# Scheduling of the next group's piece and XQ loads on the scalar queue of the DLRM/CIN kernel

A Trainium2 kernel in raw Bass, reviewed for correctness before it was run.

## The reference

~~~python
import numpy as np
import jax
import jax.numpy as jnp
def _softmax(x, axis=-1):
    return jax.nn.softmax(x, axis=axis)
def _gelu(x):
    return jax.nn.gelu(x, approximate=True)
def _silu(x):
    return jax.nn.silu(x)
def _sigmoid(x):
    return jax.nn.sigmoid(x)
def _layernorm(x, axis=-1, eps=1e-05):
    m = jnp.mean(x, axis=axis, keepdims=True)
    v = jnp.var(x, axis=axis, keepdims=True)
    return (x - m) / jnp.sqrt(v + eps)
def _scatter_add(tgt, idx, src, axis=0):
    return tgt.at[idx].add(src)
def _segment_sum(src, seg, n):
    return jax.ops.segment_sum(src, seg, n)
kernel_name = 'mk_dlrm_tower_d1_rec_r8_d5b4e5'
def setup_inputs(seed: int=0):
    np.random.seed(seed)
    _w = jnp.asarray
    def _rec_inputs():
        import jax
        import jax.numpy as jnp
        _tk = jax.random.key(seed)
        dense_ctx = jax.random.normal(jax.random.fold_in(_tk, 190), (2048, 16), jnp.float32)
        ids = jnp.stack([jax.random.randint(jax.random.fold_in(_tk, 200 + f), (2048,), 0, v, jnp.int32) for f, v in enumerate([1000, 1000, 1000, 125000, 1000, 125000, 1000, 12500, 1000, 125000, 12500, 12500, 125000, 1000, 12500, 125000, 125000, 12500, 1250, 125000, 1250, 12500, 12500, 1000, 1250, 1250, 1000, 1250, 1000, 1000, 1250, 1000])], axis=1)
        tbl_0 = 0.05 * jax.random.normal(jax.random.fold_in(_tk, 500 + 0), (1000, 32), jnp.float32)
        tbl_1 = 0.05 * jax.random.normal(jax.random.fold_in(_tk, 500 + 1), (1000, 32), jnp.float32)
        tbl_2 = 0.05 * jax.random.normal(jax.random.fold_in(_tk, 500 + 2), (1000, 32), jnp.float32)
        tbl_3 = 0.05 * jax.random.normal(jax.random.fold_in(_tk, 500 + 3), (125000, 32), jnp.float32)
        tbl_4 = 0.05 * jax.random.normal(jax.random.fold_in(_tk, 500 + 4), (1000, 32), jnp.float32)
        tbl_5 = 0.05 * jax.random.normal(jax.random.fold_in(_tk, 500 + 5), (125000, 32), jnp.float32)
        tbl_6 = 0.05 * jax.random.normal(jax.random.fold_in(_tk, 500 + 6), (1000, 32), jnp.float32)
        tbl_7 = 0.05 * jax.random.normal(jax.random.fold_in(_tk, 500 + 7), (12500, 32), jnp.float32)
        tbl_8 = 0.05 * jax.random.normal(jax.random.fold_in(_tk, 500 + 8), (1000, 32), jnp.float32)
        tbl_9 = 0.05 * jax.random.normal(jax.random.fold_in(_tk, 500 + 9), (125000, 32), jnp.float32)
        tbl_10 = 0.05 * jax.random.normal(jax.random.fold_in(_tk, 500 + 10), (12500, 32), jnp.float32)
        tbl_11 = 0.05 * jax.random.normal(jax.random.fold_in(_tk, 500 + 11), (12500, 32), jnp.float32)
        tbl_12 = 0.05 * jax.random.normal(jax.random.fold_in(_tk, 500 + 12), (125000, 32), jnp.float32)
        tbl_13 = 0.05 * jax.random.normal(jax.random.fold_in(_tk, 500 + 13), (1000, 32), jnp.float32)
        tbl_14 = 0.05 * jax.random.normal(jax.random.fold_in(_tk, 500 + 14), (12500, 32), jnp.float32)
        tbl_15 = 0.05 * jax.random.normal(jax.random.fold_in(_tk, 500 + 15), (125000, 32), jnp.float32)
        tbl_16 = 0.05 * jax.random.normal(jax.random.fold_in(_tk, 500 + 16), (125000, 32), jnp.float32)
        tbl_17 = 0.05 * jax.random.normal(jax.random.fold_in(_tk, 500 + 17), (12500, 32), jnp.float32)
        tbl_18 = 0.05 * jax.random.normal(jax.random.fold_in(_tk, 500 + 18), (1250, 32), jnp.float32)
        tbl_19 = 0.05 * jax.random.normal(jax.random.fold_in(_tk, 500 + 19), (125000, 32), jnp.float32)
        tbl_20 = 0.05 * jax.random.normal(jax.random.fold_in(_tk, 500 + 20), (1250, 32), jnp.float32)
        tbl_21 = 0.05 * jax.random.normal(jax.random.fold_in(_tk, 500 + 21), (12500, 32), jnp.float32)
        tbl_22 = 0.05 * jax.random.normal(jax.random.fold_in(_tk, 500 + 22), (12500, 32), jnp.float32)
        tbl_23 = 0.05 * jax.random.normal(jax.random.fold_in(_tk, 500 + 23), (1000, 32), jnp.float32)
        tbl_24 = 0.05 * jax.random.normal(jax.random.fold_in(_tk, 500 + 24), (1250, 32), jnp.float32)
        tbl_25 = 0.05 * jax.random.normal(jax.random.fold_in(_tk, 500 + 25), (1250, 32), jnp.float32)
        tbl_26 = 0.05 * jax.random.normal(jax.random.fold_in(_tk, 500 + 26), (1000, 32), jnp.float32)
        tbl_27 = 0.05 * jax.random.normal(jax.random.fold_in(_tk, 500 + 27), (1250, 32), jnp.float32)
        tbl_28 = 0.05 * jax.random.normal(jax.random.fold_in(_tk, 500 + 28), (1000, 32), jnp.float32)
        tbl_29 = 0.05 * jax.random.normal(jax.random.fold_in(_tk, 500 + 29), (1000, 32), jnp.float32)
        tbl_30 = 0.05 * jax.random.normal(jax.random.fold_in(_tk, 500 + 30), (1250, 32), jnp.float32)
        tbl_31 = 0.05 * jax.random.normal(jax.random.fold_in(_tk, 500 + 31), (1000, 32), jnp.float32)
        _rk = jax.random.fold_in(_tk, 7)
        W_top1 = 0.0830455 * jax.random.normal(jax.random.fold_in(_tk, 801), (145, 512), jnp.float32)
        W_top2 = 0.0441942 * jax.random.normal(jax.random.fold_in(_tk, 802), (512, 256), jnp.float32)
        W_top3 = 0.0625 * jax.random.normal(jax.random.fold_in(_tk, 803), (256, 1), jnp.float32)
        b_top1 = jnp.zeros((512,), jnp.float32)
        b_top2 = jnp.zeros((256,), jnp.float32)
        return (dense_ctx, ids, tbl_0, tbl_1, tbl_2, tbl_3, tbl_4, tbl_5, tbl_6, tbl_7, tbl_8, tbl_9, tbl_10, tbl_11, tbl_12, tbl_13, tbl_14, tbl_15, tbl_16, tbl_17, tbl_18, tbl_19, tbl_20, tbl_21, tbl_22, tbl_23, tbl_24, tbl_25, tbl_26, tbl_27, tbl_28, tbl_29, tbl_30, tbl_31, W_top1, b_top1, W_top2, b_top2, W_top3)
    dense_ctx, ids, tbl_0, tbl_1, tbl_2, tbl_3, tbl_4, tbl_5, tbl_6, tbl_7, tbl_8, tbl_9, tbl_10, tbl_11, tbl_12, tbl_13, tbl_14, tbl_15, tbl_16, tbl_17, tbl_18, tbl_19, tbl_20, tbl_21, tbl_22, tbl_23, tbl_24, tbl_25, tbl_26, tbl_27, tbl_28, tbl_29, tbl_30, tbl_31, W_top1, b_top1, W_top2, b_top2, W_top3 = _rec_inputs()
    def _L0_rec_setup():
        import jax, jax.numpy as jnp
        import numpy as np
        def _cin(x, Ws, bs):
            B, F, D = x.shape
            h = x
            directs = []
            n_layers = len(Ws)
            for i, (W, b) in enumerate(zip(Ws, bs)):
                O = W.shape[0]
                H = h.shape[1]
                z = jnp.einsum('bhd,bmd,ohm->bod', h, x, W.reshape(O, H, F))
                z = jax.nn.relu(z + b[None, :, None])
                if i < n_layers - 1:
                    half = O // 2
                    h, direct = (z[:, :half, :], z[:, half:, :])
                else:
                    direct = z
                directs.append(direct)
            out = jnp.concatenate(directs, axis=1)
            return jnp.sum(out, axis=-1)
        key = jax.random.key(seed)
        ks = jax.random.split(key, 4)
        B, F, D = (256, 32, 32)
        x = jax.random.normal(ks[0], (B, F, D), dtype=jnp.float32)
        W0 = jax.random.normal(ks[1], (128, 32 * F), dtype=jnp.float32) * 0.05
        W1 = jax.random.normal(ks[2], (128, 64 * F), dtype=jnp.float32) * 0.05
        W2 = jax.random.normal(ks[3], (1, 64 * F), dtype=jnp.float32) * 0.05
        return {'x': x, 'W0': W0, 'b0': jnp.zeros((128,), jnp.float32), 'W1': W1, 'b1': jnp.zeros((128,), jnp.float32), 'W2': W2, 'b2': jnp.zeros((1,), jnp.float32)}
    _L0_rec_all = _L0_rec_setup()
    _L0_rec_in = {k: v for k, v in _L0_rec_all.items() if k in ('W0', 'b0', 'W1', 'b1', 'W2', 'b2')}
    del _L0_rec_all
    return {'dense_ctx': dense_ctx, 'ids': ids, 'tbl_0': tbl_0, 'tbl_1': tbl_1, 'tbl_2': tbl_2, 'tbl_3': tbl_3, 'tbl_4': tbl_4, 'tbl_5': tbl_5, 'tbl_6': tbl_6, 'tbl_7': tbl_7, 'tbl_8': tbl_8, 'tbl_9': tbl_9, 'tbl_10': tbl_10, 'tbl_11': tbl_11, 'tbl_12': tbl_12, 'tbl_13': tbl_13, 'tbl_14': tbl_14, 'tbl_15': tbl_15, 'tbl_16': tbl_16, 'tbl_17': tbl_17, 'tbl_18': tbl_18, 'tbl_19': tbl_19, 'tbl_20': tbl_20, 'tbl_21': tbl_21, 'tbl_22': tbl_22, 'tbl_23': tbl_23, 'tbl_24': tbl_24, 'tbl_25': tbl_25, 'tbl_26': tbl_26, 'tbl_27': tbl_27, 'tbl_28': tbl_28, 'tbl_29': tbl_29, 'tbl_30': tbl_30, 'tbl_31': tbl_31, 'W_top1': W_top1, 'b_top1': b_top1, 'W_top2': W_top2, 'b_top2': b_top2, 'W_top3': W_top3, 'L0_rec_W0': _L0_rec_in['W0'], 'L0_rec_b0': _L0_rec_in['b0'], 'L0_rec_W1': _L0_rec_in['W1'], 'L0_rec_b1': _L0_rec_in['b1'], 'L0_rec_W2': _L0_rec_in['W2'], 'L0_rec_b2': _L0_rec_in['b2']}
def reference(dense_ctx, ids, tbl_0, tbl_1, tbl_2, tbl_3, tbl_4, tbl_5, tbl_6, tbl_7, tbl_8, tbl_9, tbl_10, tbl_11, tbl_12, tbl_13, tbl_14, tbl_15, tbl_16, tbl_17, tbl_18, tbl_19, tbl_20, tbl_21, tbl_22, tbl_23, tbl_24, tbl_25, tbl_26, tbl_27, tbl_28, tbl_29, tbl_30, tbl_31, W_top1, b_top1, W_top2, b_top2, W_top3, L0_rec_W0, L0_rec_b0, L0_rec_W1, L0_rec_b1, L0_rec_W2, L0_rec_b2):
    import jax
    import jax.numpy as jnp
    def _L0_rec_ref(x, W0, b0, W1, b1, W2, b2):
        import jax, jax.numpy as jnp
        import numpy as np
        def _cin(x, Ws, bs):
            B, F, D = x.shape
            h = x
            directs = []
            n_layers = len(Ws)
            for i, (W, b) in enumerate(zip(Ws, bs)):
                O = W.shape[0]
                H = h.shape[1]
                z = jnp.einsum('bhd,bmd,ohm->bod', h, x, W.reshape(O, H, F))
                z = jax.nn.relu(z + b[None, :, None])
                if i < n_layers - 1:
                    half = O // 2
                    h, direct = (z[:, :half, :], z[:, half:, :])
                else:
                    direct = z
                directs.append(direct)
            out = jnp.concatenate(directs, axis=1)
            return jnp.sum(out, axis=-1)
        return _cin(x, (W0, W1, W2), (b0, b1, b2))
    e = jnp.stack([tbl_0[ids[:, 0]], tbl_1[ids[:, 1]], tbl_2[ids[:, 2]], tbl_3[ids[:, 3]], tbl_4[ids[:, 4]], tbl_5[ids[:, 5]], tbl_6[ids[:, 6]], tbl_7[ids[:, 7]], tbl_8[ids[:, 8]], tbl_9[ids[:, 9]], tbl_10[ids[:, 10]], tbl_11[ids[:, 11]], tbl_12[ids[:, 12]], tbl_13[ids[:, 13]], tbl_14[ids[:, 14]], tbl_15[ids[:, 15]], tbl_16[ids[:, 16]], tbl_17[ids[:, 17]], tbl_18[ids[:, 18]], tbl_19[ids[:, 19]], tbl_20[ids[:, 20]], tbl_21[ids[:, 21]], tbl_22[ids[:, 22]], tbl_23[ids[:, 23]], tbl_24[ids[:, 24]], tbl_25[ids[:, 25]], tbl_26[ids[:, 26]], tbl_27[ids[:, 27]], tbl_28[ids[:, 28]], tbl_29[ids[:, 29]], tbl_30[ids[:, 30]], tbl_31[ids[:, 31]]], axis=1)
    z = _L0_rec_ref(e, L0_rec_W0, L0_rec_b0, L0_rec_W1, L0_rec_b1, L0_rec_W2, L0_rec_b2)
    z = z.reshape(z.shape[0], -1)
    h = jnp.concatenate([z, dense_ctx], axis=1)
    h = jnp.maximum(h @ W_top1 + b_top1, 0.0)
    h = jnp.maximum(h @ W_top2 + b_top2, 0.0)
    y = h @ W_top3
    return y
_drawn_inputs = setup_inputs
def setup_inputs(seed=0):
    import zlib
    import numpy as np
    out = dict(_drawn_inputs(seed))
    spreads = {'b_top1': (0.0, 2.0),
     'b_top2': (0.0, 0.458),
     'L0_rec_b0': (0.0, 0.1),
     'L0_rec_b1': (0.0, 0.1)}
    factors = {'tbl_0': 8.0,
     'tbl_1': 8.0,
     'tbl_2': 8.0,
     'tbl_3': 8.0,
     'tbl_4': 8.0,
     'tbl_5': 8.0,
     'tbl_6': 8.0,
     'tbl_7': 8.0,
     'tbl_8': 8.0,
     'tbl_9': 8.0,
     'tbl_10': 8.0,
     'tbl_11': 8.0,
     'tbl_12': 8.0,
     'tbl_13': 8.0,
     'tbl_14': 8.0,
     'tbl_15': 8.0,
     'tbl_16': 8.0,
     'tbl_17': 8.0,
     'tbl_18': 8.0,
     'tbl_19': 8.0,
     'tbl_20': 8.0,
     'tbl_21': 8.0,
     'tbl_22': 8.0,
     'tbl_23': 8.0,
     'tbl_24': 8.0,
     'tbl_25': 8.0,
     'tbl_26': 8.0,
     'tbl_27': 8.0,
     'tbl_28': 8.0,
     'tbl_29': 8.0,
     'tbl_30': 8.0,
     'tbl_31': 8.0,
     'L0_rec_W0': 8.0,
     'L0_rec_W1': 3.571,
     'L0_rec_W2': 8.0,
     'dense_ctx': 3.643}
    for name, (base, spread) in spreads.items():
        noise = np.random.default_rng([zlib.crc32(name.encode()), seed]).standard_normal(out[name].shape)
        drawn = base * np.exp(spread * noise) if base else spread * noise
        out[name] = jnp.asarray(drawn.astype(out[name].dtype))
    for name, factor in factors.items():
        out[name] = (out[name] * factor).astype(out[name].dtype)
    return out
~~~

## The kernel before

This version passed the check below.

~~~python
import concourse.bass as bass
from concourse import mybir
from contextlib import ExitStack
F32 = mybir.dt.float32
F32R = mybir.dt.float32r
I32 = mybir.dt.int32
ALU = mybir.AluOpType
ACT = mybir.ActivationFunctionType
AX = mybir.AxisListType
B, F, D = 2048, 32, 32
O = 128
H = O // 2
DENSE, HID1, HID2 = 16, 512, 256
G = B // 128
CH = 8
T = 512
SB = T // D
NQ = G * CH
L0_TILES = 4
L1_TILES = 16
N_SEL = L0_TILES + 1 + L1_TILES
LAG = 5
P_RING, PART_RING, WHOLE_RING, BX_RING = 3, 4, 4, 2
PIECE_DMAS = 2
L0_STREAM = [("L0", 0, "v", True), ("L0", 1, "v", True), ("L0x", 0, "v", True)]
STREAM = [("L0", 0, "v", True), ("L1", 0, "g", False), ("L0", 1, "v", True), ("L1", 1, "g", False),
          ("L0x", 0, "v", True), ("L1", 2, "g", False), ("L1", 3, "v", True), ("L1", 4, "g", False),
          ("L1", 5, "v", True), ("L1", 6, "g", False), ("L1", 7, "v", True)]
LAST_STREAM = [k for k in STREAM if k[0] == "L1"]
WHOLE_TILES = [L0_TILES + 1 + 2 * k[1] + t for k in STREAM if not k[3] for t in range(2)]
NS, N0 = len(STREAM), len(L0_STREAM)
L0X_AT = STREAM.index(L0_STREAM[-1])
AT_Z1 = LAG - 1
AT_Z0 = L0X_AT + LAG
AT_H1LO = 6
AT_DIRECT = 7
AT_V = 7
AT_Q = 9
PEELED = 2
GATHER_C, GATHER_S = 2, 3
LOAD_C = 6
AT_X = 1
AT_XHI = 2
AT_XLO = 4
AT_LOAD = 6
AT_REFILL = 1
def is_made(by):
    return lambda k: k[2] == by
def is_split(k):
    return k[3]
def is_whole(k):
    return not k[3]
class Slot:
    def __init__(self, g, c, s, stream, prologue=False):
        self.kind, self.tile, self.maker, self.split = stream[s]
        before = L0_STREAM[:s + 1] if prologue else L0_STREAM + STREAM * c + stream[:s + 1]
        def count(which):
            return sum(map(which, before))
        def over_groups(which):
            return count(which) if prologue else g * sum(map(which, STREAM * CH)) + count(which)
        self.done = over_groups(bool)
        self.made_v, self.made_g = over_groups(is_made("v")), over_groups(is_made("g"))
        self.parts = over_groups(is_split)
        self.bank = (count(is_made("v")) - 1) % 2
        self.p = (count(is_split) - 1) % P_RING if self.split else (count(is_whole) - 1) % WHOLE_RING
        self.part = (count(is_split) - 1) % PART_RING
        if self.maker == "g":
            n = count(is_made("g"))
            self.bx = (n - 1) % BX_RING
            self.bx_uses = g * (sum(map(is_made("g"), STREAM * CH)) // BX_RING) + (n - 1) // BX_RING + 1
            known = before if isinstance(g, int) and g == 0 else STREAM * 2 + before[N0:]
            at = [i for i, k in enumerate(known) if is_whole(k)]
            self.free = self.done - (at[-1] - at[-1 - WHOLE_RING]) if len(at) > WHOLE_RING else None
            self.bx_free = self.made_g - BX_RING if len(at) > BX_RING else None
        q = CH * g + c
        if self.kind == "L1":
            self.piece, self.q = c, q
        elif prologue:
            self.piece, self.q, self.group = 0, 0, 0
        else:
            self.piece, self.q = (c + 1) % CH, q + 1
            self.group = g + (c + 1) // CH
assert all(sum(map(which, STREAM)) * CH % ring == 0
           for which, ring in ((is_split, P_RING), (is_split, PART_RING), (is_whole, WHOLE_RING),
                               (is_made("g"), BX_RING), (is_made("v"), 2)))
assert all(not (k[2] == "g" and (k[3] or k[0] != "L1")) for k in STREAM)
MADE_V, MADE_G = sum(map(is_made("v"), STREAM)), sum(map(is_made("g"), STREAM))
def slots_of(g, c, last=False):
    stream = LAST_STREAM if last else STREAM
    return [Slot(g, c, s, stream) for s in range(len(stream))]
def prologue_slots():
    return [Slot(0, 0, s, L0_STREAM, prologue=True) for s in range(N0)]
def back(g, c, s, k, slots):
    if s >= k:
        return slots[s - k]
    if c == 0 and isinstance(g, int) and g == 0:
        return None
    return slots_of(g - 1 if c == 0 else g, (c - 1) % CH)[s - k]
def build(nc, tables, dense_ctx, ids, W_top1, b_top1, W_top2, b_top2, W_top3, W0, b0, W1, b1, W2, b2,
          sel_c, ident_c, ones_c, out):
    ctx = ExitStack()
    with ctx:
        def sb(name, shape, dt=F32):
            return ctx.enter_context(nc.sbuf_tensor(name, shape, dt))
        def ps(name, shape):
            return ctx.enter_context(nc.psum_tensor(name, shape, F32))
        def sem(name):
            return ctx.enter_context(nc.semaphore(name))
        idx = sb("idx", [128, F], I32)
        rows = sb("rows", [128, F * D])
        X = sb("X", [128, 2 * T])
        Xparts = sb("Xparts", [128, 2, 2 * T], F32R)
        S = sb("S", [128, CH, T], F32R)
        xrep = sb("xrep", [128, CH, T])
        XQ = sb("XQ", [128, 2, T])
        BX = sb("BX", [128, BX_RING, 2, T])
        P = sb("P", [128, P_RING, 2, T])
        Pw = sb("Pw", [128, WHOLE_RING, 2, T])
        Phi = sb("Phi", [128, PART_RING, 2, T], F32R)
        Plo = sb("Plo", [128, PART_RING, 2, T], F32R)
        outs = sb("outs", [128, 4, T])
        hdup = outs[:, 0:2, :]
        direct = outs[:, 2:4, :]
        h1f = sb("h1f", [H, T])
        h1 = sb("h1", [128, T], F32R)
        Qp = sb("Qp", [128, T])
        Qt = sb("Qt", [128, T])
        z2s = sb("z2s", [128, G * 2, SB])
        feat = sb("feat", [128, 4, G * 2 * SB])
        Sel = sb("Sel", [128, N_SEL, 128], F32R)
        Whi = sb("Whi", [128, N_SEL, 128], F32R)
        Wlo = sb("Wlo", [128, N_SEL, 128], F32R)
        Wf = sb("Wf", [128, len(WHOLE_TILES), 128])
        w2f = sb("w2f", [128, F])
        W2p = sb("W2p", [128, 2, 4, 128], F32R)
        ident = sb("ident", [128, 128])
        ones4 = sb("ones4", [128, 4])
        b0t, b1t, b2t = sb("b0t", [128, 1]), sb("b1t", [128, 1]), sb("b2t", [128, 1])
        bt1, bt2 = sb("bt1", [128, 4]), sb("bt2", [128, 2])
        wt1 = sb("wt1", [128, HID1])
        wta = sb("wta", [36, 4, HID1])
        wt2 = sb("wt2", [128, 4, HID2])
        wt3 = sb("wt3", [128, 2, 1])
        dense = sb("dense", [128, G, DENSE])
        w1s = Pw[:, 0:2, :, :].rearrange("p r t n -> p (r t n)")
        w1p = Pw[:, 2:4, :, :].rearrange("p r t n -> p (r t n)")
        flat = xrep[:, :, :].rearrange("p c n -> p (c n)")
        selF = flat[:, 0:N_SEL * 128]
        w0s = flat[:, 3072:4096]
        ws = P[:, 0, :, :].rearrange("p t n -> p (t n)")[:, 0:5 * 128].rearrange("p (k n) -> p k n", k=5)
        z2r = Qt
        aux = outs[0:36, :, :]
        hid1 = Pw[:, :, :, :].rearrange("p (e r) t n -> p e (r t) n", e=2)
        hid2 = xrep[:, 0:4, :].rearrange("p (e m) n -> p e m n", e=2)
        y = xrep[0:1, 4:8, :]
        pB = ps("pB", [128, 2, 2, T])
        pz0 = ps("pz0", [128, T])
        pz1 = ps("pz1", [128, 2, T])
        pV = ps("pV", [128, T])
        setup_w = sem("setup_w")
        setup_c = sem("setup_c")
        idx_loaded = sem("idx_loaded")
        gathered = sem("gathered")
        zeroed = sem("zeroed")
        w1_laid = sem("w1_laid")
        ws_zero = sem("ws_zero")
        ws_laid = sem("ws_laid")
        w_turned = sem("w_turned")
        w_hi = sem("w_hi")
        w_lo = sem("w_lo")
        sel_ready = sem("sel_ready")
        x_ready = sem("x_ready")
        xhi_ready = sem("xhi_ready")
        xlo_ready = sem("xlo_ready")
        piece_loaded = [sem(f"piece_loaded{c}") for c in range(CH)]
        xq_loaded = [sem(f"xq_loaded{h}") for h in range(2)]
        bcast_ready = sem("bcast_ready")
        made_v = sem("made_v")
        made_g = sem("made_g")
        bx_loaded = [sem(f"bx_loaded{r}") for r in range(BX_RING)]
        hi_ready = sem("hi_ready")
        lo_ready = sem("lo_ready")
        main_done = sem("main_done")
        h0_ready = sem("h0_ready")
        z0_read = sem("z0_read")
        h1_ready = sem("h1_ready")
        h1lo_ready = sem("h1lo_ready")
        z1_read = sem("z1_read")
        direct_used = sem("direct_used")
        v_done = sem("v_done")
        q_done = sem("q_done")
        qt_done = sem("qt_done")
        z2_sum = sem("z2_sum")
        z2_relu = sem("z2_relu")
        z2_row = sem("z2_row")
        dense_turned = sem("dense_turned")
        aux_ready = sem("aux_ready")
        hid1_done, hid1_act = sem("hid1_done"), sem("hid1_act")
        hid2_done, hid2_act = sem("hid2_done"), sem("hid2_act")
        y_done, y_copied, stored = sem("y_done"), sem("y_copied"), sem("stored")
        ids_g = ids.rearrange("(g p) f -> g p f", p=128)
        block = ctx.enter_context(nc.Block())
        @block.sync
        def _(sp):
            def load_idx(g):
                sp.dma_start(idx[:, :], ids_g[g]).then_inc(idx_loaded, 16)
            def chunk(g, c, load_next, last=False):
                for x in [x for x in slots_of(g, c, last) if x.maker == "g"]:
                    if x.bx_free is not None:
                        sp.wait_ge(made_g, x.bx_free)
                    if x.tile == 0:
                        if load_next and c == GATHER_C:
                            sp.wait_ge(gathered, (g + 1) * (16 * F))
                            load_idx(g + 1)
                        sp.wait_ge(piece_loaded[c], (g + 1) * (16 * PIECE_DMAS))
                    for t in range(2):
                        k = 2 * x.tile + t
                        sp.dma_start(BX[:, x.bx, t, :], xrep[8 * k:8 * k + 8, c, :].unsqueeze(1)
                                     .broadcast_to([8, 16, T])).then_inc(bx_loaded[x.bx], 16)
            load_idx(0)
            sp.dma_start(w0s, W0).then_inc(setup_w, 16)
            sp.dma_start(ident[:, :], ident_c).then_inc(setup_w, 16)
            sp.dma_start(w1s, W1).then_inc(setup_w, 16)
            sp.dma_start(w2f[0:H, :], W2.rearrange("o (h m) -> (o h) m", m=F)).then_inc(setup_w, 16)
            sp.dma_start(w2f[H:128, :], W2.rearrange("o (h m) -> (o h) m", m=F)).then_inc(setup_w, 16)
            sp.dma_start(selF, sel_c).then_inc(setup_w, 16)
            sp.dma_start(b0t[:, :], b0.rearrange("(p o) -> p o", o=1)).then_inc(setup_w, 16)
            sp.dma_start(b1t[:, :], b1.rearrange("(p o) -> p o", o=1)).then_inc(setup_w, 16)
            sp.wait_ge(zeroed, 2)
            sp.dma_start(ones4[:, :], ones_c).then_inc(setup_c, 16)
            sp.dma_start(b2t[:, :], b2.rearrange("(p o) -> p o", o=1).broadcast_to([128, 1])).then_inc(setup_c, 16)
            sp.dma_start(bt1[:, :], b_top1.rearrange("(m p) -> p m", p=128),
                         allow_slow_non_contiguous=True).then_inc(setup_c, 16)
            sp.dma_start(bt2[:, :], b_top2.rearrange("(m p) -> p m", p=128),
                         allow_slow_non_contiguous=True).then_inc(setup_c, 16)
            sp.dma_start(wt1[:, :], W_top1[0:128, :]).then_inc(setup_c, 16)
            for bq in range(4):
                sp.dma_start(wta[0:DENSE, bq, :], W_top1[129:145, :]).then_inc(setup_c, 16)
                sp.dma_start(wta[32 + bq:33 + bq, bq, :], W_top1[128:129, :]).then_inc(setup_c, 16)
            sp.dma_start(wt2[:, :, :], W_top2.rearrange("(k p) n -> p k n", p=128)).then_inc(setup_c, 16)
            sp.dma_start(wt3[:, :, :], W_top3.rearrange("(k p) n -> p k n", p=128),
                         allow_slow_non_contiguous=True).then_inc(setup_c, 16)
            sp.dma_start(dense[:, :, :], dense_ctx.rearrange("(g p) c -> p g c", p=128)).then_inc(setup_c, 16)
            for c in range(PEELED):
                chunk(0, c, False)
            with sp.Fori(0, G - 1) as i:
                for c in range(PEELED, CH):
                    chunk(i, c, True)
                for c in range(PEELED):
                    chunk(i + 1, c, False)
            for c in range(PEELED, CH):
                chunk(G - 1, c, False, last=c == CH - 1)
            for bq in range(4):
                sp.wait_ge(y_copied, bq + 1)
                sp.dma_start(out.rearrange("(g q r) o -> q o g r", q=4, r=32)[bq],
                             y[0:1, bq, :].rearrange("p (g r) -> p g r", r=32)).then_inc(stored, 16)
            sp.wait_ge(stored, 64)
        @block.gpsimd
        def _(pool):
            def gather(f):
                nc.gpsimd.indirect_dma_start(
                    rows[:, f * D:(f + 1) * D], None, tables[f],
                    bass.IndirectOffsetOnAxis(ap=idx[:, f:f + 1], axis=0)).then_inc(gathered, 16)
            def product(x):
                if x.maker != "g":
                    return
                if x.tile == 0:
                    pool.wait_ge(h0_ready, x.q + 1)
                if x.free is not None:
                    pool.wait_ge(main_done, x.free)
                pool.wait_ge(bx_loaded[x.bx], x.bx_uses * 32)
                nc.gpsimd.tensor_tensor(Pw[:, x.p, :, :], BX[:, x.bx, :, :],
                                        hdup[:, x.piece % 2, :].unsqueeze(1).broadcast_to([128, 2, T]),
                                        ALU.mult).then_inc(made_g, 1)
            def chunk(g, c, load_next, last=False):
                for s, x in enumerate(slots_of(g, c, last)):
                    if load_next and c == GATHER_C and s == GATHER_S:
                        pool.wait_ge(idx_loaded, (g + 2) * 16)
                        pool.wait_ge(x_ready, g + 1)
                    product(x)
                    if load_next and GATHER_C <= c < GATHER_C + 4 and GATHER_S <= s < GATHER_S + 8:
                        gather((c - GATHER_C) * 8 + s - GATHER_S)
            pool.wait_ge(idx_loaded, 16)
            for f in range(F):
                gather(f)
            nc.gpsimd.memset(S[64:128, :, :].bitcast(F32), 0.0).then_inc(zeroed, 1)
            nc.gpsimd.memset(wta[:, :, :], 0.0).then_inc(zeroed, 1)
            for c in range(PEELED):
                chunk(0, c, False)
            with pool.Fori(0, G - 1) as i:
                for c in range(PEELED, CH):
                    chunk(i, c, True)
                for c in range(PEELED):
                    chunk(i + 1, c, False)
            for c in range(PEELED, CH):
                chunk(G - 1, c, False, last=c == CH - 1)
        @block.vector
        def _(dve):
            def product(x):
                if x.maker != "v":
                    return
                dve.wait_ge(bcast_ready, x.made_v)
                if x.kind == "L1":
                    dve.wait_ge(h0_ready, x.q + 1)
                    other = hdup[:, x.piece % 2, :]
                else:
                    dve.wait_ge(piece_loaded[x.piece], (x.group + 1) * (16 * PIECE_DMAS))
                    other = xrep[:, x.piece, :]
                if x.kind == "L0x":
                    nc.vector.tensor_tensor(P[:, x.p, 0, :], pB[:, x.bank, 0, :], other,
                                            ALU.mult).then_inc(made_v, 1)
                else:
                    nc.vector.tensor_tensor(P[:, x.p, :, :], pB[:, x.bank, :, :],
                                            other.unsqueeze(1).broadcast_to([128, 2, T]),
                                            ALU.mult).then_inc(made_v, 1)
            def low_part(x):
                if x is None or not x.split:
                    return
                dve.wait_ge(hi_ready, x.parts)
                if x.kind == "L0x":
                    part = Phi[64:128, x.part, 0, :]
                    nc.vector.tensor_tensor(part, P[64:128, x.p, 0, :], part.bitcast(F32),
                                            ALU.subtract).then_inc(lo_ready, 1)
                else:
                    nc.vector.tensor_tensor(Plo[:, x.part, :, :], P[:, x.p, :, :],
                                            Phi[:, x.part, :, :].bitcast(F32), ALU.subtract).then_inc(lo_ready, 1)
            def h1_low(q):
                dve.wait_ge(h1_ready, q)
                nc.vector.tensor_tensor(h1[H:128, :], h1f[:, :], h1[0:H, :].bitcast(F32),
                                        ALU.subtract).then_inc(h1lo_ready, 1)
            def direct_sum(g, c, q):
                dve.wait_ge(z1_read, q)
                nc.vector.tensor_reduce(
                    feat[:, c % 4, bass.ds(g * 32 + (c // 4) * SB, SB)],
                    direct[:, c % 2, :].rearrange("p (b d) -> p b d", d=D), AX.X, ALU.add).then_inc(direct_used, 1)
            def z2_product(g, half, q):
                dve.wait_ge(v_done, q)
                dve.wait_ge(xq_loaded[half], (g + 1) * 16)
                nc.vector.tensor_tensor(Qp[:, :], pV[:, :], XQ[:, half, :], ALU.mult).then_inc(q_done, 1)
            def z2_turn(n):
                dve.wait_ge(q_done, n)
                nc.vector.transpose(Qt[:, :], Qp[:, :]).then_inc(qt_done, 1)
            def z2_reduce(n):
                dve.wait_ge(qt_done, n)
                nc.vector.tensor_reduce(z2s[:, bass.ds(n - 1, 1), :].rearrange("p o b -> p (o b)"),
                                        Qt[:, :].rearrange("p (b m) -> p b m", m=F), AX.X,
                                        ALU.add).then_inc(z2_sum, 1)
            def turn_rows(g):
                dve.wait_ge(gathered, (g + 1) * (16 * F))
                nc.vector.transpose(X[:, :].rearrange("p (b d) -> p d b", d=D),
                                    rows[:, :].rearrange("p (f d) -> p d f", d=D)).then_inc(x_ready, 1)
            def x_low(g):
                dve.wait_ge(xhi_ready, g + 1)
                nc.vector.tensor_tensor(Xparts[:, 1, :], X[:, :], Xparts[:, 0, :].bitcast(F32),
                                        ALU.subtract).then_inc(xlo_ready, 1)
            def chunk(g, c, load_next, last=False):
                q = CH * g + c
                slots = slots_of(g, c, last)
                first = isinstance(g, int) and g == 0 and c == 0
                for s, x in enumerate(slots):
                    product(x)
                    turn = c % 4 == 0 and not first and s == AT_Q + 1
                    n = 2 * g + c // 4
                    if turn:
                        z2_turn(n)
                    low_part(back(g, c, s, 1, slots))
                    if turn:
                        z2_reduce(n)
                    if s == AT_H1LO and not first:
                        h1_low(q)
                    if s == AT_DIRECT and not first:
                        direct_sum(g if c else g - 1, (c - 1) % CH, q)
                    if c % 4 == 0 and not first and s == AT_Q:
                        z2_product(g if c else g - 1, (c // 4 + 1) % 2, q)
                    if load_next and c == LOAD_C and s == AT_X:
                        for k in range(CH):
                            dve.wait_ge(piece_loaded[k], (g + 1) * (16 * PIECE_DMAS))
                        for half in range(2):
                            dve.wait_ge(xq_loaded[half], (g + 1) * 16)
                        turn_rows(g + 1)
                    if load_next and c == LOAD_C and s == AT_XLO:
                        x_low(g + 1)
            nc.vector.memset(ws[:, 4, :], 0.0).then_inc(ws_zero, 1)
            dve.wait_ge(setup_w, 16 * 8)
            dve.wait_ge(ws_zero, 1)
            nc.vector.tensor_copy(ws[:, 0, 0:128:4], w0s[:, 0:1024:33])
            for s in range(1, 16):
                n = F - s
                dst = ws[:, s // 4, s % 4:128:4]
                nc.vector.tensor_tensor(dst[:, 0:n], w0s[:, s:s + 33 * (n - 1) + 1:33],
                                        w0s[:, 32 * s:32 * s + 33 * (n - 1) + 1:33], ALU.add)
                a, b = 1024 - 32 * s, 32 - s
                nc.vector.tensor_tensor(dst[:, n:32], w0s[:, a:a + 33 * (s - 1) + 1:33],
                                        w0s[:, b:b + 33 * (s - 1) + 1:33], ALU.add)
            for r in range(2):
                last = nc.vector.tensor_tensor(ws[:, 4, 64 * r:64 * r + 64:4], w0s[:, 16:16 + 33 * 15 + 1:33],
                                               w0s[:, 512:512 + 33 * 15 + 1:33], ALU.add)
            last.then_inc(ws_laid, 1)
            nc.vector.tensor_copy(w1p.rearrange("p (m h) -> p m h", h=H),
                                  w1s.rearrange("p (h m) -> p m h", m=F)).then_inc(w1_laid, 1)
            nc.vector.tensor_copy(Sel[:, :, :].rearrange("p k n -> p (k n)"), selF).then_inc(sel_ready, 1)
            nc.vector.memset(W2p[:, :, :, :].bitcast(F32), 0.0).then_inc(w_lo, 1)
            dve.wait_ge(w_lo, 1)
            for bq in range(4):
                last = nc.vector.tensor_copy(W2p[:, 0, bq, 32 * bq:32 * bq + 32], w2f[:, :])
            last.then_inc(w_lo, 1)
            dve.wait_ge(w_lo, 2)
            for bq in range(4):
                cols = slice(32 * bq, 32 * bq + 32)
                last = nc.vector.tensor_tensor(W2p[:, 1, bq, cols], w2f[:, :], W2p[:, 0, bq, cols].bitcast(F32),
                                               ALU.subtract)
            last.then_inc(w_lo, 1)
            turn_rows(0)
            dve.wait_ge(w_hi, 4)
            nc.vector.tensor_tensor(Wlo[:, 0:4, :], pz0[:, :].rearrange("p (k n) -> p k n", n=128),
                                    Whi[:, 0:4, :].bitcast(F32), ALU.subtract)
            nc.vector.tensor_tensor(Wlo[:, 4, :], pV[:, 0:128], Whi[:, 4, :].bitcast(F32), ALU.subtract)
            nc.vector.tensor_tensor(Wlo[:, 5:N_SEL, :], pB[:, :, :, :].rearrange("p a t (k n) -> p (a t k) n", n=128),
                                    Whi[:, 5:N_SEL, :].bitcast(F32), ALU.subtract).then_inc(w_lo, 1)
            x_low(0)
            for x in prologue_slots():
                product(x)
                low_part(x)
            for c in range(PEELED):
                chunk(0, c, False)
            with dve.Fori(0, G - 1) as i:
                for c in range(PEELED, CH):
                    chunk(i, c, True)
                for c in range(PEELED):
                    chunk(i + 1, c, False)
            for c in range(PEELED, CH):
                chunk(G - 1, c, False, last=c == CH - 1)
            low_part(slots_of(G - 1, CH - 1, True)[-1])
            h1_low(NQ)
            direct_sum(G - 1, CH - 1, NQ)
            dve.wait_ge(direct_used, NQ)
            nc.vector.memset(aux, 0.0).then_inc(zeroed, 1)
            z2_product(G - 1, 1, NQ)
            z2_turn(2 * G)
            z2_reduce(2 * G)
        @block.scalar
        def _(act):
            def high_part(x):
                if not x.split:
                    return
                act.wait_ge(made_v, x.made_v)
                if x.kind == "L0x":
                    nc.scalar.copy(Phi[:, x.part, 0, :], P[:, x.p, 0, :]).then_inc(hi_ready, 1)
                else:
                    nc.scalar.copy(Phi[:, x.part, :, :], P[:, x.p, :, :]).then_inc(hi_ready, 1)
            def x_high(g):
                act.wait_ge(x_ready, g + 1)
                nc.scalar.copy(Xparts[:, 0, :], X[:, :]).then_inc(xhi_ready, 1)
            def load_piece(c):
                part = slice(32 * (c % 4), 32 * (c % 4) + 32)
                cols = slice(T * (c // 4), T * (c // 4) + T)
                act.dma_start(S[0:64, c, :].bitcast(F32),
                              Xparts[part, :, cols].bitcast(F32)).then_inc(piece_loaded[c], 16)
                act.dma_start(xrep[:, c, :], X[part, cols].unsqueeze(1)
                              .broadcast_to([32, 4, T])).then_inc(piece_loaded[c], 16)
            def load_xq(half):
                act.dma_start(XQ[:, half, :], X[:, half * T:half * T + T]).then_inc(xq_loaded[half], 16)
            def chunk_is_made(q):
                act.wait_ge(made_v, q * MADE_V + N0)
                act.wait_ge(made_g, q * MADE_G)
            def z1_out(c, q, main):
                act.wait_ge(main_done, main)
                if not isinstance(q, int) or q > 1:
                    act.wait_ge(v_done, q - 1)
                z = pz1[:, c % 2, :]
                nc.scalar.activation(h1[0:H, :], z[0:H, :], ACT.Relu, bias=b1t[0:H, :])
                nc.scalar.activation(h1f[:, :], z[0:H, :], ACT.Relu, bias=b1t[0:H, :]).then_inc(h1_ready, 1)
                nc.scalar.activation(direct[H:128, c % 2, :], z[H:128, :], ACT.Relu,
                                     bias=b1t[H:128, :]).then_inc(z1_read, 1)
            def z0_out(c, main, used):
                act.wait_ge(main_done, main)
                nc.scalar.activation(hdup[0:H, c % 2, :], pz0[0:H, :], ACT.Relu, bias=b0t[0:H, :])
                nc.scalar.activation(hdup[H:128, c % 2, :], pz0[0:H, :], ACT.Relu,
                                     bias=b0t[0:H, :]).then_inc(h0_ready, 1)
                if used is not None:
                    act.wait_ge(direct_used, used)
                nc.scalar.activation(direct[0:H, c % 2, :], pz0[H:128, :], ACT.Relu,
                                     bias=b0t[H:128, :]).then_inc(z0_read, 1)
            def chunk(g, c, load_next, last=False):
                q = CH * g + c
                first = isinstance(g, int) and g == 0 and c == 0
                loaded = not (isinstance(g, int) and g == 0)
                for s, x in enumerate(slots_of(g, c, last)):
                    high_part(x)
                    if s == AT_Z1 and not first:
                        z1_out((c - 1) % CH, q, q * NS + N0)
                    if s == AT_Z0 and not last:
                        if not first:
                            chunk_is_made(q)
                        z0_out((c + 1) % CH, q * NS + (N0 + L0X_AT + 1), None if first else q)
                    if load_next and c == LOAD_C and s == AT_XHI:
                        x_high(g + 1)
                    if load_next and c == LOAD_C and s == AT_LOAD:
                        act.wait_ge(xlo_ready, g + 2)
                        act.wait_ge(q_done, g * 2 + 1)
                        chunk_is_made(q)
                        for k in range(c):
                            load_piece(k)
                        load_xq(0)
                    if s == AT_REFILL:
                        if load_next and c == LOAD_C + 1:
                            chunk_is_made(q)
                            load_piece(c - 1)
                        if loaded and c == 0:
                            chunk_is_made(q)
                            load_piece(CH - 1)
                        if loaded and c == 1:
                            act.wait_ge(q_done, g * 2)
                            load_xq(1)
            x_high(0)
            act.wait_ge(w_turned, 3)
            turned = [(slice(0, 4), pz0[:, :].rearrange("p (k n) -> p k n", n=128)),
                      (slice(4, 5), pV[:, 0:128].rearrange("p (k n) -> p k n", n=128)),
                      (slice(5, 13), pB[:, 0, :, :].rearrange("p t (k n) -> p (t k) n", n=128)),
                      (slice(13, 21), pB[:, 1, :, :].rearrange("p t (k n) -> p (t k) n", n=128))]
            for k, psum in turned:
                for n, tile in enumerate(WHOLE_TILES):
                    if k.start <= tile < k.stop:
                        nc.scalar.copy(Wf[:, n, :], psum[:, tile - k.start, :])
                nc.scalar.copy(Whi[:, k, :], psum).then_inc(w_hi, 1)
            act.wait_ge(xlo_ready, 1)
            act.wait_ge(ws_laid, 1)
            act.wait_ge(sel_ready, 1)
            for c in range(CH):
                load_piece(c)
                if c == 3:
                    load_xq(0)
            load_xq(1)
            for x in prologue_slots():
                high_part(x)
            z0_out(0, N0, None)
            for c in range(PEELED):
                chunk(0, c, False)
            with act.Fori(0, G - 1) as i:
                for c in range(PEELED, CH):
                    chunk(i, c, True)
                for c in range(PEELED):
                    chunk(i + 1, c, False)
            for c in range(PEELED, CH):
                chunk(G - 1, c, False, last=c == CH - 1)
            z1_out(CH - 1, NQ, slots_of(G - 1, CH - 1, True)[-1].done)
            act.wait_ge(setup_c, 16 * 16)
            act.wait_ge(zeroed, 3)
            act.wait_ge(dense_turned, 1)
            nc.scalar.copy(aux[0:DENSE, :, :].rearrange("p q (g r) -> p q g r", r=32),
                           pB[0:DENSE, :, :, :].rearrange("p a t (g q r) -> p q (a t g) r", q=4, r=32))
            act.wait_ge(z2_sum, 2 * G)
            nc.scalar.activation(z2r[:, :], z2s[:, :, :].rearrange("p g b -> p (g b)"), ACT.Relu,
                                 bias=b2t[:, :]).then_inc(z2_relu, 1)
            act.wait_ge(z2_row, 1)
            nc.scalar.copy(aux[32:36, :, :], pV[0:4, :].unsqueeze(1).broadcast_to([4, 4, T])).then_inc(aux_ready, 1)
            def hid1_out(bq):
                for m in range(4):
                    act.wait_ge(hid1_done, 4 * bq + m + 1)
                    if bq >= 2 and m == 0:
                        act.wait_ge(hid2_done, 2 * (bq - 1))
                    nc.scalar.activation(hid1[:, bq % 2, m, :], pB[:, m // 2, m % 2, :], ACT.Relu,
                                         bias=bt1[:, m:m + 1]).then_inc(hid1_act, 1)
            def hid2_out(bq):
                for m in range(2):
                    act.wait_ge(hid2_done, 2 * bq + m + 1)
                    if bq >= 2 and m == 0:
                        act.wait_ge(y_done, bq - 1)
                    nc.scalar.activation(hid2[:, bq % 2, m, :], pz1[:, m, :], ACT.Relu,
                                         bias=bt2[:, m:m + 1]).then_inc(hid2_act, 1)
            hid1_out(0)
            for bq in range(4):
                if bq < 3:
                    hid1_out(bq + 1)
                hid2_out(bq)
                act.wait_ge(y_done, bq + 1)
                nc.scalar.copy(y[0:1, bq, :], pz0[0:1, :]).then_inc(y_copied, 1)
        @block.tensor
        def _(pe):
            def broadcast(x):
                if x.maker != "v":
                    return
                if not isinstance(x.made_v, int) or x.made_v > 2:
                    pe.wait_ge(made_v, x.made_v - 2)
                if x.kind == "L0" and x.tile == 0:
                    pe.wait_ge(piece_loaded[x.piece], (x.group + 1) * (16 * PIECE_DMAS))
                first, n = {"L0": (2 * x.tile, 2), "L0x": (4, 1), "L1": (5 + 2 * x.tile, 2)}[x.kind]
                for t in range(n):
                    last = nc.tensor.matmul(pB[:, x.bank, t, :], Sel[:, first + t, :], S[:, x.piece, :],
                                            start=True, stop=True)
                last.then_inc(bcast_ready, 1)
            def main(x):
                if x.split:
                    pe.wait_ge(lo_ready, x.parts)
                else:
                    pe.wait_ge(made_g, x.made_g)
                if x.kind == "L0x":
                    nc.tensor.matmul(pz0[:, :], Wlo[:, 4, :], Phi[:, x.part, 0, :], start=False, stop=False)
                    last = nc.tensor.matmul(pz0[:, :], Whi[:, 4, :], Phi[:, x.part, 0, :], start=False, stop=True)
                    last.then_inc(main_done, 1)
                    return
                if x.kind == "L0":
                    acc, first, opens, closes = pz0[:, :], 2 * x.tile, x.tile == 0, False
                    if opens and not (isinstance(x.q, int) and x.q == 0):
                        pe.wait_ge(z0_read, x.q)
                else:
                    acc, first, opens, closes = pz1[:, x.piece % 2, :], 5 + 2 * x.tile, x.tile == 0, x.tile == 7
                    if opens and not (isinstance(x.q, int) and x.q < 2):
                        pe.wait_ge(z1_read, x.q - 1)
                for t in range(2):
                    if x.split:
                        hi, lo = Phi[:, x.part, t, :], Plo[:, x.part, t, :]
                        nc.tensor.matmul(acc, Wlo[:, first + t, :], hi, start=opens and t == 0, stop=False)
                        nc.tensor.matmul(acc, Whi[:, first + t, :], hi, start=False, stop=False)
                        last = nc.tensor.matmul(acc, Whi[:, first + t, :], lo, start=False, stop=closes and t == 1)
                    else:
                        last = nc.tensor.matmul(acc, Wf[:, WHOLE_TILES.index(first + t), :], Pw[:, x.p, t, :],
                                                start=opens and t == 0, stop=closes and t == 1)
                last.then_inc(main_done, 1)
            def layer2(g, c, q):
                pe.wait_ge(h1lo_ready, q)
                if c % 4 == 0 and not (isinstance(g, int) and g == 0 and c == 0):
                    pe.wait_ge(q_done, 2 * g + c // 4)
                nc.tensor.matmul(pV[:, :], W2p[:, 1, c % 4, :], h1[:, :], start=c % 4 == 0, stop=False)
                nc.tensor.matmul(pV[:, :], W2p[:, 0, c % 4, :], h1[:, :], start=False,
                                 stop=c % 4 == 3).then_inc(v_done, 1)
            def chunk(g, c, last=False):
                q = CH * g + c
                slots = slots_of(g, c, last)
                first = isinstance(g, int) and g == 0 and c == 0
                for s, x in enumerate(slots):
                    broadcast(x)
                    behind = back(g, c, s, LAG, slots)
                    if behind is not None:
                        main(behind)
                    if s == AT_V and not first:
                        layer2(g if c else g - 1, (c - 1) % CH, q)
            pe.wait_ge(setup_w, 16 * 8)
            pe.wait_ge(ws_laid, 1)
            for k in range(L0_TILES):
                last = nc.tensor.transpose(pz0[:, 128 * k:128 * k + 128], ws[:, k, :], ident[:, :])
            last.then_inc(w_turned, 1)
            nc.tensor.transpose(pV[:, 0:128], ws[:, 4, :], ident[:, :]).then_inc(w_turned, 1)
            pe.wait_ge(w1_laid, 1)
            for k in range(L1_TILES):
                last = nc.tensor.transpose(pB[:, k // 8, (k // 4) % 2, 128 * (k % 4):128 * (k % 4) + 128],
                                           w1p[:, 128 * k:128 * k + 128], ident[:, :])
            last.then_inc(w_turned, 1)
            pe.wait_ge(w_lo, 4)
            pe.wait_ge(sel_ready, 1)
            pe.wait_ge(zeroed, 1)
            for x in prologue_slots():
                broadcast(x)
            for x in prologue_slots():
                main(x)
            for c in range(PEELED):
                chunk(0, c)
            with pe.Fori(0, G - 1) as i:
                for c in range(PEELED, CH):
                    chunk(i, c)
                for c in range(PEELED):
                    chunk(i + 1, c)
            for c in range(PEELED, CH):
                chunk(G - 1, c, last=c == CH - 1)
            for x in slots_of(G - 1, CH - 1, True)[-LAG:]:
                main(x)
            pe.wait_ge(made_v, slots_of(G - 1, CH - 1, True)[-1].made_v)
            pe.wait_ge(setup_c, 16 * 16)
            for g in range(G):
                last = nc.tensor.transpose(pB[0:DENSE, g // 8, (g // 4) % 2, 128 * (g % 4):128 * (g % 4) + 128],
                                           dense[:, g, :], ident[:, :])
            last.then_inc(dense_turned, 1)
            layer2(G - 1, CH - 1, NQ)
            pe.wait_ge(z2_relu, 1)
            nc.tensor.matmul(pV[0:4, :], ones4[:, :], z2r[:, :], start=True, stop=True).then_inc(z2_row, 1)
            pe.wait_ge(aux_ready, 1)
            pe.wait_ge(direct_used, NQ)
            def to_hid1(bq):
                for m in range(4):
                    cols = slice(128 * m, 128 * m + 128)
                    bank = pB[:, m // 2, m % 2, :]
                    if bq >= 1:
                        pe.wait_ge(hid1_act, 4 * (bq - 1) + m + 1)
                    nc.tensor.matmul(bank, wt1[:, cols], feat[:, bq, :], start=True, stop=False)
                    nc.tensor.matmul(bank, wta[:, bq, cols], aux[:, bq, :], start=False,
                                     stop=True).then_inc(hid1_done, 1)
            def to_hid2(bq):
                for m in range(2):
                    if m == 0:
                        pe.wait_ge(hid1_act, 4 * bq + 4)
                    if bq >= 1:
                        pe.wait_ge(hid2_act, 2 * (bq - 1) + m + 1)
                    for k in range(4):
                        last = nc.tensor.matmul(pz1[:, m, :], wt2[:, k, 128 * m:128 * m + 128],
                                                hid1[:, bq % 2, k, :], start=k == 0, stop=k == 3)
                    last.then_inc(hid2_done, 1)
            def to_y(bq):
                pe.wait_ge(hid2_act, 2 * bq + 2)
                if bq >= 1:
                    pe.wait_ge(y_copied, bq)
                for k in range(2):
                    last = nc.tensor.matmul(pz0[0:1, :], wt3[:, k, :], hid2[:, bq % 2, k, :],
                                            start=k == 0, stop=k == 1)
                last.then_inc(y_done, 1)
            to_hid1(0)
            for bq in range(4):
                if bq < 3:
                    to_hid1(bq + 1)
                to_hid2(bq)
                to_y(bq)
_FLOATS = ["dense_ctx", "ids", "W_top1", "b_top1", "W_top2", "b_top2", "W_top3",
           "L0_rec_W0", "L0_rec_b0", "L0_rec_W1", "L0_rec_b1", "L0_rec_W2", "L0_rec_b2"]
def _constants():
    import numpy as np
    sel = np.zeros((128, N_SEL, 128), np.float32)
    for part in (0, 1):
        for j in range(128):
            i, shift = j // 4, j % 4
            for t in range(L0_TILES):
                sel[2 * ((i + 4 * t + shift) % 32) + part, t, j] = 1
            sel[2 * ((i + 16) % 32) + part, L0_TILES, j] = 1
            for k in range(L1_TILES):
                sel[2 * (2 * k + j // 64) + part, L0_TILES + 1 + k, j] = 1
    ones = np.zeros((128, 4), np.float32)
    for q in range(4):
        ones[32 * q:32 * q + 32, q] = 1
    return {"sel": sel.reshape(128, -1), "ident": np.eye(128, dtype=np.float32), "ones": ones}
def kernel(**inputs):
    import numpy as np
    import concourse.bacc as bacc
    from concourse.bass_utils import run_bass_kernel_spmd
    nc = bacc.Bacc("TRN2", target_bir_lowering=False, num_devices=1)
    arrays = {}
    def dram(name, a):
        arrays[name] = np.ascontiguousarray(a)
        return nc.dram_tensor(name, a.shape, mybir.dt.from_np(a.dtype), kind="ExternalInput").ap()
    tables = [dram(f"tbl_{f}", np.asarray(inputs[f"tbl_{f}"])) for f in range(F)]
    args = [dram("in_" + n, np.asarray(inputs[n])) for n in _FLOATS]
    consts = [dram("c_" + n, a) for n, a in _constants().items()]
    out = nc.dram_tensor("y_out", (B, 1), F32, kind="ExternalOutput").ap()
    build(nc, tables, *args, *consts, out)
    r = run_bass_kernel_spmd(nc, [arrays], core_ids=[0])
    return r.results[0]["y_out"]
~~~

## The change

The change spreads the scalar queue's loads of the next group over the stream. Six pieces and half of `XQ` used to be issued together in chunk 6. Now two tables, `LOAD_AT` and `LOAD_XQ_AT`, give each piece and each `XQ` half its own (chunk, slot), so the DMA issues sit between the high-part copies and do not delay them in one burst. The waits that free each destination stay with the first load that needs them.

~~~diff
--- before.py
+++ after.py
@@ -41,10 +41,10 @@
 LOAD_C = 6
 AT_X = 1
 AT_XHI = 2
 AT_XLO = 4
-AT_LOAD = 6
-AT_REFILL = 1
+LOAD_AT = {(6, 6): 0, (6, 8): 1, (6, 10): 2, (7, 1): 3, (7, 3): 4, (7, 5): 5, (7, 7): 6, (0, 2): 7}
+LOAD_XQ_AT = {(7, 9): 0, (1, 1): 1}
 def is_made(by):
     return lambda k: k[2] == by
 def is_split(k):
     return k[3]
@@ -494,25 +494,19 @@
                             chunk_is_made(q)
                         z0_out((c + 1) % CH, q * NS + (N0 + L0X_AT + 1), None if first else q)
                     if load_next and c == LOAD_C and s == AT_XHI:
                         x_high(g + 1)
-                    if load_next and c == LOAD_C and s == AT_LOAD:
+                    piece = LOAD_AT.get((c, s)) if (load_next if c >= LOAD_C else loaded) else None
+                    half = LOAD_XQ_AT.get((c, s)) if (load_next if c >= LOAD_C else loaded) else None
+                    if piece == 0:
                         act.wait_ge(xlo_ready, g + 2)
-                        act.wait_ge(q_done, g * 2 + 1)
+                    if piece in (0, 6, 7):
                         chunk_is_made(q)
-                        for k in range(c):
-                            load_piece(k)
-                        load_xq(0)
-                    if s == AT_REFILL:
-                        if load_next and c == LOAD_C + 1:
-                            chunk_is_made(q)
-                            load_piece(c - 1)
-                        if loaded and c == 0:
-                            chunk_is_made(q)
-                            load_piece(CH - 1)
-                        if loaded and c == 1:
-                            act.wait_ge(q_done, g * 2)
-                            load_xq(1)
+                    if piece is not None:
+                        load_piece(piece)
+                    if half is not None:
+                        act.wait_ge(q_done, g * 2 + 1 - half)
+                        load_xq(half)
             x_high(0)
             act.wait_ge(w_turned, 3)
             turned = [(slice(0, 4), pz0[:, :].rearrange("p (k n) -> p k n", n=128)),
                       (slice(4, 5), pV[:, 0:128].rearrange("p (k n) -> p k n", n=128)),
~~~

## The check

The check is the build for the chip, then a run in the instruction-level simulator with its race detector on. The run must end, and the outputs must be finite and agree with the reference within bounds. The ways it can end:

A. it passes
B. a data race: two accesses to the same memory (SBUF, PSUM or DRAM) that nothing orders, a PSUM bank conflict among them
C. a semaphore race: a wait that different increments can meet, or an increment or clear that is not ordered with a wait and can change what the wait sees
D. deadlock or hang: instructions wait on each other for ever, whether the build finds the cycle, the simulator stops, or the run times out
E. NaN or inf turns up in an output or on the way
F. wrong values: finite, but they differ from the reference by more than the check allows
G. a read of memory that was never written or still holds another tile's data, or an access out of bounds
H. the build refuses the kernel: no space, an operand or instruction that the hardware rules do not allow, or a check of the builder such as low-precision accumulation
I. the chip stops the program with an error

## The review, before the run

Only the scalar engine's program changes. It moves the writes of `S[0:64, c]`, `xrep[:, c]` and `XQ[:, half]`, and with them the increments of `piece_loaded` and `xq_loaded`.

**Overwriting a piece still in use (highest risk).** Readers of piece k are:
- the PE broadcasts (`S`);
- the DVE L0 products (`xrep`);
- the sync queue's BX DMAs (`xrep`).

L1 of piece k runs in chunk k, and its L0 runs in chunk k-1. `chunk_is_made(q)` waits for `q * MADE_V + N0` and `q * MADE_G`, with MADE_V = 6, MADE_G = 5, N0 = 3.
- Piece 0 at (6,6), group 0: q = 6, so made_v ≥ 39 and made_g ≥ 30. Chunks 0 to 5 are made, which frees pieces 0 to 5.
- Pieces 1 to 5 at (6,8) through (7,5) have no wait of their own. They follow piece 0 on the same in-order queue, so its wait covers them.
- Piece 6 at (7,7): q = 7, so 45 and 35. Chunk 6 is made.
- Piece 7 at (0,2) of the next group: q = 8, so 51 and 40. Chunk 7 is made.

The chains are complete. PE reads reach made_v through `bcast_ready`. BX reads reach made_g through `bx_loaded`.

**Source X and Xparts.** `xlo_ready, g + 2` is still waited before piece 0, and every later load follows it. DVE overwrites X at (6,1) of the next group, after waiting for all eight `piece_loaded` and both `xq_loaded`. The latest loads, (0,2) and (1,1), lie well before that. `x_high` overwrites Xparts only after `x_ready`, which follows those waits.

**XQ.** The wait is `g * 2 + 1 - half`.
- Half 0 at (7,9) waits for 2g+1, the `z2_product` of chunk 4.
- Half 1 at (1,1), where g is already the new group, waits for 2g, the product made in chunk 0.

Both thresholds equal the old ones. Half 0 is next needed in chunk 4 of the next group, so the later slot does no harm.

**Counts per trip.** Each key fires once per group. Chunks 6 and 7 are gated by `load_next`, chunks 0 and 1 by `loaded`. The peeled group 0 has `loaded` false. The last group has `load_next` false, so `LAST_STREAM`'s six slots issue nothing. The loop's `i + 1` chunks load piece 7 and half 1. Each `piece_loaded[c]` gains 32 per group and each `xq_loaded` 16, matching the waits. Zero values are handled by `is not None`.

**Semaphore ordering.** Two DMAs share each `piece_loaded`, but every wait asks for the full multiple of 32. The Trainium skill's "DMA: Bandwidth & Descriptors" says that only the full count means all data landed. Group g+2's increments cannot begin before the waits on g+1's count, through the same made and x_ready chains.

**Deadlock.**
- PE and DVE need piece 0 at (7,0), still issued at (6,6). Piece 1 is needed at (0,0) and issued at (6,8); piece 2 at (1,0) and issued at (6,10). Piece 6 is first needed in chunk 5.
- At (0,2) the scalar engine waits for chunk 7's last pool product, slot 9. Its `Pw` slot is freed by the main of (7,1), which PE runs at (7,6). That needs nothing from the scalar engine beyond (0,2).
- The waits at (7,7) and (7,9) concern work already past.

**Hidden dependence on moved waits.** Phi reuse is seven or eight slots apart, and `made_v` through `bcast_ready` covers mains six slots back. `hdup` has its own `chunk_is_made` in the z0 step. `h1` has `v_done`, and `direct` has `direct_used`. None used the moved waits.

**Build and numerics.** `AT_LOAD` and `AT_REFILL` have no remaining use. Subtraction on loop expressions already occurs (`q - 1`). Slots 0 to 10 exist in `STREAM`. No arithmetic, shape or dtype changes.

Least trusted: pieces 1 to 5, which inherit piece 0's wait. In-order issue on the scalar queue closes it, as it did when one wait covered six loads.

Chances: A 95%, B 1.5%, C 1%, D 1%, E 0.2%, F 0.6%, G 0.2%, H 0.4%, I 0.1%.

Forecast: A.

## The result

The version passed the check.

## Why

The moved loads keep every ordering they need; pieces 0 to 5 lose only the wait on `q_done`, which served `XQ`. The places below are in order of risk, with (c, s) meaning chunk and slot.

**Piece 7 at (0, 2).** This load has the least cover besides its own wait. The last reader of `xrep[:, 7]` is the BX DMA for the pool product at (7, 9). `chunk_is_made(q)` with q = 8 asks for made_g ≥ 40 after group 0.
- Without that wait, PE's program order shows mains only up to (7, 7) when the scalar engine reaches (0, 2). That proves only made_g ≥ 35 + 4 = 39.
- The BX DMA for (7, 9) could then still be reading. Dropping 7 from `if piece in (0, 6, 7):` would open a race between two DMAs (not run).

**Pieces 0 to 6.** Pieces 0 to 5 need chunks 0 to 5 made: 6·6 + 3 = 39 and 6·5 = 30 in group 0. Piece 0 waits for that, and pieces 1 to 5 are later on the same queue. Piece 6 waits for 45 and 35. There is a second cover: `z1_out` at slot 4 waits `main_done` for the whole previous chunk, and each main waits for its product. What the `chunk_is_made` waits at (6, 6) and (7, 7) order is therefore covered twice.

**The source.** Only piece 0 waits `xlo_ready`. This works because (6, 6) is the earliest key in the cycle. A table that put another piece at (6, 4), before piece 0, would read `Xparts[:, 1]` before `x_low` had surely finished (not run). DVE turns the next rows into X only after full counts on all eight `piece_loaded` and both `xq_loaded`.

**XQ.** `g * 2 + 1 - half` gives 2g + 1 for half 0 at (7, 9) and 2g for half 1 at (1, 1), the old thresholds. These are the counts after DVE's products at (4, 9) and (0, 9).
- Writing `g * 2 + half` would make half 1 wait for 2g + 1.
- In code order, the waiter is the scalar engine at (1, 1). The holder is DVE's `z2_product` at (4, 9) of the same group, which comes later.
- DVE cannot get there without `hi_ready` from the scalar copy at (1, 2), which stands behind the wait. The kernel would hang (not run).

**Once per group.** The loop runs i = 0 to 14. Chunks 6 and 7 load under `load_next`, and chunks 0 and 1 of `i + 1` under `loaded`. Each `piece_loaded` gains 32 and each `xq_loaded` gains 16 per trip, as the waits expect. `if piece is not None` matters: a plain truth test would skip piece 0, and PE would wait for ever at (7, 0) (not run).

**The wait at (0, 2) closes no cycle.** At (0, 2) the holder, the pool product (7, 9), is earlier in code order. It needs the main of (7, 1), issued by PE at (7, 6). The high parts that PE's mains up to that one rest on come from scalar copies already issued.

The passing run decides the result. It does not say which of the doubled waits was needed, nor whether the spread shortens the kernel.

## On a chip

The pass shows nothing about time: whether the spread issues really relieve the scalar queue was not measured in anything shown. The landing of each piece on a chip rests on the code waiting for the full total of both its DMAs, 32 per group, which the Trainium skill's "DMA: Bandwidth & Descriptors" says is the only count that proves all data has landed.

## The review in hindsight

The forecast was right. The deciding step was "Pieces 1 to 5 at (6,8) through (7,5) have no wait of their own. They follow piece 0 on the same in-order queue", together with the worked counts 39/30, 45/35 and 51/40.

One side statement is wrong, without effect on the conclusion. "`LAST_STREAM`'s six slots" should be eight, since `STREAM` holds L1 tiles 0 to 7; nothing is issued there because `load_next` is false. "Phi reuse is seven or eight slots apart" is right for the full stream: split tiles sit at slots 0, 2, 4, 6, 8 and 10 of 11 and the ring has four entries. Both distances exceed the six slots that the argument needs.

The review named pieces 1 to 5 as least trusted. Piece 7 deserved that place: its wait is the only thing ordering the load after the BX DMA of (7, 9), while `z1_out` at (6, 4) already covers pieces 0 to 5.

## What to carry to other kernels

When a burst of loads is spread over a schedule, check that the load carrying the shared wait is still issued first, and that each later one stays on the same in-order queue. Then recount, per destination, the last reader before the new slot, including DMAs that read it on another queue. For each moved wait, check that its threshold is produced by work that does not itself stand behind the wait.
